# A change to a kernel

A Trainium2 kernel in Tile for eight cores. Each change is traced through the code before it is run; then its result is given, and at the end why.

## The inputs

From the reference program:

~~~python
kernel_name = 'mk_macaron_d1_jaxref_r8_a2d548'
~~~

The reference program's inputs, by name, type and shape, before any split over the cores:

~~~text
L0_attn_x: bfloat16 [16, 256, 128]
L0_attn_ln_w: bfloat16 [128]
L0_attn_ln_b: bfloat16 [128]
L0_attn_wq: bfloat16 [16, 128, 8]
L0_attn_wk: bfloat16 [16, 128, 8]
L0_attn_wv: bfloat16 [16, 128, 8]
L0_attn_wo: bfloat16 [128, 128]
L0_ffn_ln1_weight: bfloat16 [128]
L0_ffn_ln1_bias: bfloat16 [128]
L0_ffn_ln2_weight: bfloat16 [128]
L0_ffn_ln2_bias: bfloat16 [128]
L0_ffn_qkv_weight: bfloat16 [256, 128]
L0_ffn_proj_weight: bfloat16 [128, 128]
L0_ffn_router_weight: bfloat16 [128, 8]
L0_ffn_moe_w1: bfloat16 [8, 128, 512]
L0_ffn_moe_w2: bfloat16 [8, 512, 128]
~~~

## The kernel

This version passes the check below.

~~~python
import numpy as np
import ml_dtypes
from contextlib import ExitStack
from concourse import bass, mybir
BF = mybir.dt.bfloat16
F32 = mybir.dt.float32
I32 = mybir.dt.int32
ALU = mybir.AluOpType
ACTF = mybir.ActivationFunctionType
AX = mybir.AxisListType
ET = mybir.EngineType
GROUPS = [list(range(8))]
EPS = 1e-5
NEG = -1.0e9
ISQ8 = 1.0 / (8.0 ** 0.5)
CAP = 1280.0
LO, HI = 1.0e-15, 1.0e15
LNEXP = "natural_log_exp_and_others"
def input_shard_spec():
    return {"L0_attn_x": (None, ("core_a", "core_b", "hbm"), None)}
class K:
    pass
def bc(ap, axis, n):
    u = ap.unsqueeze(axis)
    shape = list(u.shape)
    shape[axis] = n
    return u.broadcast_to(shape)
def const_table():
    p = np.arange(128)
    f = np.arange(128)
    cols = {}
    cols["ident"] = (f[None] == p[:, None])
    cols["kmask"] = ((f[None] >> 4) == ((p[:, None] >> 3) & 7))
    cols["vmask"] = ((f[None, :64] >> 3) == (p[:, None] >> 4))
    cols["cneg"] = np.where(f[None, :16] < (p[:, None] & 15), NEG, 0.0)
    cols["rmask"] = (f[None, :4] == (p[:, None] >> 5))
    i, r4, b8 = p >> 5, (p >> 3) & 3, p & 7
    t = 32 * r4 + 4 * b8 + i
    cols["tri"] = (t[:, None] <= t[None, :])
    cols["lt"] = ((f[None] >> 3) == (p[:, None] >> 3)) & (f[None] > p[:, None])
    cols["ssum"] = (f[None, :16] == (p[:, None] >> 3))
    cols["ga"] = ((f[None] >> 3) > (p[:, None] & 15))
    cols["gb"] = ((f[None] >> 3) == (p[:, None] & 15))
    cols["ones"] = np.ones((128, 1))
    cols["cm"] = (f[None, :8] > (p[:, None] >> 4))
    off, o = {}, 0
    for n, a in cols.items():
        off[n] = (o, o + a.shape[1])
        o += a.shape[1]
    return np.concatenate([np.asarray(a, np.float32) for a in cols.values()], 1).astype(ml_dtypes.bfloat16), off
def setup(k):
    nc, cp, ins = k.nc, k.const, k.ins
    tab, off = const_table()
    dram = nc.inline_tensor(tab, name="ctab")
    xt = k.work.tile([128, 4, 128], BF, name="xt")
    qk = cp.tile([128, 2, 128], BF, name="qkraw")
    ct = cp.tile([128, tab.shape[1]], BF, name="ctab_sb")
    lnb = cp.tile([128, 6], BF, name="lnb")
    pw = cp.tile([128, 128], BF, name="pwraw")
    k.wr = cp.tile([128, 8], BF, name="wr")
    k.w1 = cp.tile([128, 8, 512], BF, name="w1")
    k.w2 = cp.tile([128, 8, 4, 128], BF, name="w2")
    names = ["L0_ffn_ln1_weight", "L0_ffn_ln1_bias", "L0_ffn_ln2_weight", "L0_ffn_ln2_bias", "L0_attn_ln_w", "L0_attn_ln_b"]
    def lnload(q, j):
        q.dma_start(out=lnb[:, j : j + 1], in_=ins[names[j]].rearrange("(p o) -> p o", o=1))
    def wload(e):
        nc.sync.dma_start(out=k.w1[:, e : e + 2, :], in_=ins["L0_ffn_moe_w1"][e : e + 2].rearrange("e h f -> h e f"))
        nc.sync.dma_start(out=k.w2[:, e : e + 2, :, :], in_=ins["L0_ffn_moe_w2"][e : e + 2].rearrange("e (t p) h -> p e t h", p=128))
    nc.sync.dma_start(out=xt[:].rearrange("p a b -> p (a b)"), in_=ins["L0_attn_x"].rearrange("s (b i) h -> (s b) (i h)", i=4))
    nc.scalar.dma_start(out=ct[:], in_=dram[:, :])
    for n, (a, b) in off.items():
        setattr(k, n, ct[:, a:b])
    nc.sync.dma_start(out=qk[:], in_=ins["L0_ffn_qkv_weight"].rearrange("(a p) h -> p a h", p=128))
    lnload(nc.sync, 0)
    lnload(nc.sync, 1)
    nc.sync.dma_start(out=pw[:], in_=ins["L0_ffn_proj_weight"][:, :])
    wload(0)
    lnload(nc.sync, 2)
    lnload(nc.sync, 3)
    nc.sync.dma_start(out=k.wr[:], in_=ins["L0_ffn_router_weight"][:, :])
    for e in (2, 4, 6):
        wload(e)
    k.awo = cp.tile([128, 128], BF, name="awo")
    nc.sync.dma_start(out=k.awo[:], in_=ins["L0_attn_wo"][:, :])
    lnload(nc.sync, 4)
    lnload(nc.sync, 5)
    k.aw = []
    for n in ["L0_attn_wq", "L0_attn_wk", "L0_attn_wv"]:
        t = cp.tile([128, 16, 8], BF, name=n + "_s")
        nc.sync.dma_start(out=t[:], in_=ins[n].rearrange("h p e -> p h e"))
        k.aw.append(t[:].rearrange("p h e -> p (h e)"))
    k.wqm = cp.tile([128, 4, 128], BF, name="wqm")
    nc.gpsimd.memset(k.wqm[:], 0.0)
    k.wsrc = cp.tile([128, 512], BF, name="wsrc")
    nc.vector.memset(k.wsrc[:], 0.0)
    warm(k, 4, 8)
    k.ok = cp.tile([128, 12], F32, name="ok")
    k.eps = cp.tile([128, 6], F32, name="epsc")
    nc.vector.memset(k.eps[:, 0:1], EPS)
    nc.vector.memset(k.eps[:, 1:2], EPS * EPS)
    nc.vector.memset(k.eps[:, 2:6], -0.5)
    nc.scalar.preload_act_table_set(LNEXP)
    k.lnv = cp.tile([128, 6], F32, name="lnv")
    nc.gpsimd.tensor_copy(k.lnv[:, 0:2], lnb[:, 0:2])
    k.wqkv = cp.tile([128, 4, 64], BF, name="wqkv")
    def early():
        for a in range(2):
            pt = k.bank(6 + a, [128, 128], BF, "wt")
            nc.tensor.transpose(pt[:], qk[:, a, :], k.ident)
            nc.vector.tensor_copy(
                k.wqkv[:, :, 32 * a : 32 * a + 32].rearrange("p x (v d) -> p v x d", v=4),
                pt[:].rearrange("p (v x d) -> p v x d", v=4, x=4),
            )
    def late():
        nc.gpsimd.tensor_copy(k.lnv[:, 2:6], lnb[:, 2:6])
        k.wp = cp.tile([128, 2, 128], BF, name="wp")
        pwp = cp.tile([128, 2, 64], BF, name="pwperm")
        nc.gpsimd.tensor_copy(pwp[:].rearrange("p j (v d) -> p j v d", v=8), pw[:].rearrange("p (v j d) -> p j v d", v=8, j=2))
        pt = k.bank(4, [128, 2, 128], BF, "wt")
        for j in range(2):
            for p in range(2):
                nc.tensor.transpose(pt[64 * p : 64 * p + 64, j, :], pwp[:, j, :], k.ident)
        nc.scalar.copy(k.wp[:], pt[:])
        cmf = cp.tile([128, 1], F32, name="cmf")
        nc.gpsimd.tensor_copy(cmf[:], k.cm[:, bass.ds(k.pid, 1)])
        k.cmf = cmf
    def late2():
        k.gmat = cp.tile([128, 128], BF, name="gmat")
        nc.vector.scalar_tensor_tensor(k.gmat[:], k.gb, k.cmf[:], k.ga, ALU.mult, ALU.add)
        for hh in range(4):
            o = k.wqm[:, hh, :].rearrange("p (g x e) -> p g x e", x=4, e=8)[:, :, hh, :]
            nc.vector.tensor_copy(o, k.aw[0].rearrange("p (g x e) -> p g x e", x=4, e=8)[:, :, hh, :])
    k.early, k.late, k.late2 = early, late, late2
    return xt
def warm(k, bank, n, cols=512, src=None):
    if k.safe:
        return
    t = k.bank(bank, [128, 512], F32, "warm")
    for _ in range(n):
        k.nc.tensor.matmul(t[:, 0:cols], k.wsrc[:, 0:128], (k.wsrc if src is None else src)[:, 0:cols], start=True, stop=True)
def affine_evac(k, dst, src, col, on_act):
    w, b = k.lnv[:, col : col + 1], k.lnv[:, col + 1 : col + 2]
    if on_act:
        k.nc.scalar.activation(dst, src, ACTF.Identity, bias=b, scale=w)
    else:
        k.nc.vector.tensor_scalar(dst, src, w, b, ALU.mult, ALU.add)
class LayerNorm:
    def __init__(self, k, src, mv, n, fused, name):
        self.k, self.src, self.mv, self.n, self.j = k, src, mv, n, 1 if fused else 0
        self.st = k.small.tile([128, 4, 6], F32, name=name + "st", tag="st")
        self.rr = k.small.tile([128, 4], F32, name=name + "rr", tag="rr")
    def stats(self, q):
        V = self.k.nc.vector
        for i in (2 * q, 2 * q + 1):
            V.bn_stats(self.st[:, i, :], self.src[i])
        for i in (2 * q, 2 * q + 1):
            V.bn_aggr(self.mv[:, i, :], self.st[:, i, :])
    def rstd(self, q):
        A, rr, j = self.k.nc.scalar, self.rr[:, 2 * q : 2 * q + 2], self.j
        A.activation(rr, self.mv[:, 2 * q : 2 * q + 2, 1], ACTF.Ln, bias=self.k.eps[:, j : j + 1], scale=(1.0 + EPS) if j else 1.0)
        A.activation(rr, rr, ACTF.Exp, scale=-0.5)
    def norm(self, i):
        self.k.nc.vector.tensor_scalar(self.n[:, i, :], self.src[i], self.mv[:, i, 0:1], self.rr[:, i : i + 1], ALU.subtract, ALU.mult)
def rstd0(k, mv):
    r0 = k.small.tile([128, 4], F32, name="r0", tag="r0")
    k.nc.gpsimd.tensor_scalar(r0[:], mv[:, :, 1], EPS, None, ALU.add)
    k.nc.gpsimd.tensor_tensor(r0[:], r0[:], k.eps[:, 2:6], ALU.pow)
    return r0
def neg_row_max(k, kx, qt):
    nc, wk = k.nc, k.work
    nm = wk.tile([128, 2, 2, 128], BF, name="nm", tag="nm")
    for p in range(2):
        sS = k.bank(4 + p, [128, 2, 128], F32, "sS")
        nc.tensor.matmul(sS[:], k.cmS, bc(k.ident, 1, 2), start=True, stop=False)
        for b in range(8):
            nc.tensor.matmul(
                sS[32 * (b % 4) : 32 * (b % 4) + 32, b // 4, :],
                qt[64 * p : 64 * p + 64, b].rearrange("h j s -> h (j s)"),
                kx[64 * p : 64 * p + 64, b].rearrange("h a t -> h (a t)"),
                start=False, stop=(b >= 4), tile_position=(64 * p, 32 * (b % 4)),
            )
        mx = k.small.tile([128, 2, 8], F32, name="mx", tag="mx")
        nc.vector.tensor_reduce(mx[:], sS[:].rearrange("h g (a t) -> h g a t", a=8), AX.X, ALU.max)
        for g in range(2):
            nc.vector.tensor_scalar(nm[:, p, g, :].rearrange("h (a t) -> h a t", a=8), bc(mx[:, g, :], 2, 16), -1.0, None, ALU.mult)
    return nm
def check(k, rl, col):
    t = k.small.tile(list(rl.shape), F32, name="ck", tag="ck%d" % rl.shape[1])
    k.nc.vector.tensor_scalar(t[:], rl, LO, 1.0, ALU.is_gt, ALU.min, accum_out=k.ok[:, col : col + 1])
    k.nc.vector.tensor_scalar(t[:], rl, HI, 1.0, ALU.is_lt, ALU.min, accum_out=k.ok[:, col + 1 : col + 2])
def ffn(k, xs, tag, send, early=None, late=None, late2=None, tail=None):
    nc, wk = k.nc, k.work
    V, A, G, T = nc.vector, nc.scalar, nc.gpsimd, nc.tensor
    mv = k.small.tile([128, 4, 2], F32, name="mv", tag="mv")
    n = wk.tile([128, 4, 128], BF, name="n", tag="n")
    if tag == "2":
        warm(k, 5, 9)
    ln = LayerNorm(k, xs, mv, n, True, "l0")
    ln.stats(0)
    ln.rstd(0)
    ln.stats(1)
    if early is not None:
        early()
    ln.norm(0)
    ln.norm(1)
    ln.rstd(1)
    ln.norm(2)
    ln.norm(3)
    warm(k, 5, 2)
    lts = []
    for q in range(2):
        pt = k.bank(q, [128, 2, 128], BF, "pt")
        for p in range(2):
            T.transpose(pt[:, p, :], n[:, 2 * q + p, :], k.ident)
        lt = wk.tile([128, 2, 8, 16], BF, name="ltr", tag="ltr%d" % q)
        affine_evac(k, lt[:], pt[:].rearrange("h p (s b) -> h p b s", b=8), 0, True)
        lts.append(lt)
        if q == 0:
            warm(k, 6, 1, 256)
    km = bc(k.kmask.rearrange("h (a t) -> h a t", t=16), 1, 8)
    cm = bc(bc(k.cneg, 1, 2), 1, 8)
    kvs, qts, kxs, sTs = [], [], [], {}
    for q in range(2):
        kvX = k.bank(2 + q, [128, 2, 128], F32, "kvX")
        qY = k.bank(4 + q, [128, 2, 128], F32, "qY")
        for x in range(2):
            for p in range(2):
                T.matmul(kvX[64 * p : 64 * p + 64, x, :], k.wqkv[:, 2 + x, :], lts[q][:, p].rearrange("h b s -> h (b s)"), start=True, stop=True)
        for x in range(2):
            for p in range(2):
                T.matmul(qY[64 * p : 64 * p + 64, x, :], k.wqkv[:, x, :], lts[q][:, p].rearrange("h b s -> h (b s)"), start=True, stop=True)
        kv = wk.tile([128, 2, 8, 16], BF, name="kv", tag="kv%d" % q)
        kvo = kv[:].rearrange("h x b t -> h x (b t)")
        if q == 0:
            V.tensor_copy(kvo, kvX[:])
        else:
            A.copy(kvo, kvX[:])
        qt = wk.tile([128, 8, 2, 16], BF, name="qt", tag="qt%d" % q)
        A.activation(qt[:].rearrange("h b j s -> h j b s"), qY[:].rearrange("h j (b s) -> h j b s", s=16), ACTF.Copy, scale=ISQ8)
        kx = wk.tile([128, 8, 8, 16], BF, name="kx", tag="kx%d" % q)
        V.tensor_tensor(kx[:], bc(kv[:, 0], 2, 8), km, ALU.mult)
        kvs.append(kv)
        qts.append(qt)
        kxs.append(kx)
    for q, p in ((0, 0), (0, 1), (1, 0), (1, 1)):
        sTs[q, p] = k.bank((6 + p) if q == 0 else p, [128, 8, 32], F32, "sT")
        T.matmul(sTs[q, p][:], k.ident, cm, start=True, stop=False)
    r0 = rstd0(k, mv)
    h = wk.tile([128, 4, 128], BF, name="h", tag="h")
    for i in range(4):
        G.tensor_scalar(h[:, i, :], xs[i], mv[:, i, 0:1], r0[:, i : i + 1], ALU.subtract, ALU.mult)
    pTs, vxts = [], []
    for q in range(2):
        kx = kxs[q]
        pT = wk.tile([128, 2, 8, 32], BF, name="pT", tag="pT%d" % q)
        if k.safe:
            nm = neg_row_max(k, kx, qts[q])
        for p in range(2):
            sT = sTs[q, p]
            for b in range(8):
                T.matmul(
                    sT[:, b, :],
                    kx[64 * p : 64 * p + 64, b].rearrange("h a t -> h (a t)"),
                    qts[q][64 * p : 64 * p + 64, b].rearrange("h j s -> h (j s)"),
                    start=False, stop=(b == 7 and not k.safe),
                )
            if k.safe:
                for g in range(2):
                    T.matmul(sT[:, 4 * g : 4 * g + 4, :], nm[:, p, g, :], k.ident, start=False, stop=(g == 1))
            A.activation(pT[:, p], sT[:], ACTF.Exp)
        pTs.append(pT)
    if late is not None:
        late()
    for q in range(2):
        vxt = wk.tile([128, 8, 8, 16], BF, name="vxt", tag="vxt%d" % q)
        V.tensor_tensor(vxt[:], bc(kvs[q][:, 1], 2, 8), km, ALU.mult)
        vxts.append(vxt)
    psls, psos, rls, ots = [], [], [], []
    vxs = []
    psvs = []
    for q in range(2):
        psv = k.bank(2 + q, [128, 8, 128], BF, "psv")
        psl = k.bank(5 if q == 0 else 7, [128, 8, 32], F32, "psl")
        for b in range(8):
            T.transpose(psv[:, b, :], vxts[q][:, b].rearrange("h a t -> h (a t)"), k.ident)
        for p in range(2):
            T.matmul(psl[64 * p : 64 * p + 64], k.vmask, pTs[q][:, p], start=True, stop=True)
        rl = wk.tile([128, 8, 32], F32, name="rl", tag="rl%d" % q)
        A.activation(rl[:], psl[:], ACTF.Ln)
        A.activation(rl[:], rl[:], ACTF.Exp, scale=-1.0)
        vx = wk.tile([128, 8, 128], BF, name="vx", tag="vx%d" % q)
        V.tensor_copy(vx[:], psv[:])
        rls.append(rl)
        vxs.append(vx)
    psps = [None] * 4
    def hres(i):
        psps[i] = k.bank(i, [128, 128], F32, "psp")
        T.matmul(psps[i][:], k.ident, h[:, i, :], start=True, stop=False)
    for q in range(2):
        pso = k.bank(4 if q == 0 else 6, [128, 8, 32], F32, "pso")
        for p in range(2):
            for b in range(8):
                T.matmul(pso[64 * p : 64 * p + 64, b, :], vxs[q][:, b, 64 * p : 64 * p + 64], pTs[q][:, p, b, :], start=True, stop=True)
        ot = wk.tile([128, 32, 8], BF, name="ot", tag="ot%d" % q)
        V.tensor_tensor(ot[:].rearrange("h m b -> h b m"), pso[:], rls[q][:], ALU.mult)
        ots.append(ot)
    for i in range(4):
        hres(i)
    for q in range(2):
        for p in range(2):
            i = 2 * q + p
            for j in range(2):
                T.matmul(
                    psps[i][:],
                    ots[q][64 * p : 64 * p + 64, 16 * j : 16 * j + 16, :].rearrange("h s b -> h (s b)"),
                    k.wp[64 * p : 64 * p + 64, j, :],
                    start=False, stop=(j == 1),
                )
    src2 = [t[:] for t in psps]
    mv2 = k.small.tile([128, 4, 2], F32, name="mv2", tag="mv")
    n2 = wk.tile([128, 4, 128], BF, name="n2", tag="n")
    p1s, acts, held = {}, {}, []
    lg = k.small.tile([128, 4, 8], F32, name="lg", tag="lg")
    acc = wk.tile([128, 4, 128], F32, name="acc", tag="acc")
    pr = []
    def width(it):
        return 256 if it < 8 else 128
    def tiles(it):
        return (0, 1) if it < 8 else (it // 8 + 1,)
    def h1(it):
        e, w = it % 8, width(it)
        b = (6, 4, 2)[it] if it < 3 else (6 if it % 2 else 4) if it < 8 else 4 + it % 4
        p1s[it] = k.bank(b, [128, 4, w], F32, "p1")
        x = xTs[0] if it < 8 else xTs[1][:, 0:128] if it < 16 else xTs[1][:, 128:256]
        for ft in range(4):
            T.matmul(p1s[it][:, ft, :], k.w1[:, e, 128 * ft : 128 * ft + 128], x, start=True, stop=True)
    def gelu(it):
        acts[it] = k.actp.tile([128, 4, width(it)], BF, name="act", tag="act%d" % width(it))
        A.activation(acts[it][:], p1s[it][:], ACTF.Gelu)
    def residual(q):
        for i in (2 * q, 2 * q + 1):
            V.scalar_tensor_tensor(acc[:, i, :], psps[i][:], 0.5, xs[i], ALU.mult, ALU.add)
    pys, outs = {}, [wk.tile([128, 2, 128], BF, name="xo", tag="xo%s%d" % (tag, q)) for q in range(2)]
    def ymm(it):
        e, m = it % 8, len(tiles(it))
        if it < 22:
            if it % 2 == 0:
                pys[it] = k.bank(1 + (it // 2) % 3, [128, 2 * m, 128], F32, "py")
            py = [pys[it - it % 2][:, m * (it % 2) + p, :] for p in range(m)]
        else:
            py = [k.bank(3 if it == 22 else 0, [128, 128], F32, "py")[:]]
        for p in range(m):
            for ft in range(4):
                T.matmul(py[p], acts[it][:, ft, 128 * p : 128 * p + 128], k.w2[:, e, ft, :], start=(ft == 0), stop=(ft == 3))
        return py
    xTq = [wk.tile([128, 2, 128], BF, name="xT", tag="xT%d" % q) for q in range(2)]
    xTs = [t[:].rearrange("h a b -> h (a b)") for t in xTq]
    def after(q):
        pt2 = k.bank(5 if q == 0 else 0, [128, 2, 128], BF, "pt2")
        if q == 0:
            pt3 = k.bank(4, [128, 128], BF, "pt2")
            p1s[0] = k.bank(6, [128, 4, 256], F32, "p1")
            ln2.norm(0)
            T.transpose(pt2[:, 0, :], n2[:, 0, :], k.ident)
            ln2.norm(1)
            T.transpose(pt3[:], n2[:, 1, :], k.ident)
            for p in range(2):
                affine_evac(k, xTq[0][:, p, :], pt2[:, 0, :] if p == 0 else pt3[:], 2, False)
                for ft in range(4):
                    T.matmul(p1s[0][:, ft, 128 * p : 128 * p + 128], k.w1[:, 0, 128 * ft : 128 * ft + 128], xTq[0][:, p, :], start=True, stop=True)
            gelu(0)
            h1(1)
            gelu(1)
        else:
            for p in range(2):
                T.transpose(pt2[:, p, :], n2[:, 2 * q + p, :], k.ident)
            affine_evac(k, xTq[q][:], pt2[:], 2, False)
            held.append((0, ymm(0)))
            pr.append(k.bank(0, [128, 4, 8], F32, "pr"))
            for i in range(4):
                T.matmul(pr[0][:, i, :], xTs[i // 2][:, 128 * (i % 2) : 128 * (i % 2) + 128], k.wr[:], start=True, stop=True)
            V.tensor_copy(lg[:], pr[0][:])
    warm(k, 7, 5, 512)
    ln2 = LayerNorm(k, src2, mv2, n2, False, "l2")
    ln2.stats(0)
    ln2.rstd(0)
    ln2.stats(1)
    A.preload_act_table(ACTF.Gelu)
    G.tensor_scalar(ln2.rr[:, 2:4], mv2[:, 2:4, 1], EPS, None, ALU.add)
    G.tensor_tensor(ln2.rr[:, 2:4], ln2.rr[:, 2:4], k.eps[:, 2:4], ALU.pow)
    after(0)
    ln2.norm(2)
    ln2.norm(3)
    residual(1)
    residual(0)
    h1(2)
    gelu(2)
    after(1)
    h1(3)
    gelu(3)
    held.append((1, ymm(1)))
    m8 = k.small.tile([128, 4, 8], F32, name="m8", tag="m8")
    for i in range(4):
        V.max(m8[:, i, :], lg[:, i, :])
    sel = k.small.tile([128, 4, 8], BF, name="sel", tag="sel")
    V.tensor_tensor(sel[:], lg[:], m8[:, :, 1:2].broadcast_to([128, 4, 8]), ALU.is_ge)
    df = k.small.tile([128, 4], F32, name="df", tag="df")
    V.tensor_tensor(df[:], m8[:, :, 0], m8[:, :, 1], ALU.subtract)
    if late2 is not None:
        late2()
    pc = k.bank(0, [128, 8], F32, "pc")
    for i in range(4):
        T.matmul(pc[0:16, :], k.ssum, sel[:, i, :], start=(i == 0), stop=(i == 3))
    cnt = wk.tile([16, 8], BF, name="cnt", tag="cnt")
    V.tensor_copy(cnt[:], pc[0:16, :])
    cnta = wk.tile([128, 8], BF, name="cnta", tag="cnta")
    allgather(k, cnta[:], cnt[:], "R p f -> S (R p) f")
    th = k.small.tile([128, 4], F32, name="th", tag="th")
    A.activation(th[:], df[:], ACTF.Tanh, scale=0.5)
    w2h = k.small.tile([128, 4], F32, name="w2h", tag="w2h")
    V.tensor_scalar(w2h[:], th[:], -0.25, 0.25, ALU.mult, ALU.add)
    V.tensor_scalar(th[:], th[:], 0.5, None, ALU.mult)
    wa = k.small.tile([128, 4, 8], F32, name="wa", tag="wa")
    V.tensor_tensor(wa[:], lg[:], m8[:, :, 0:1].broadcast_to([128, 4, 8]), ALU.is_ge)
    V.tensor_tensor(wa[:], wa[:], bc(th[:], 2, 8), ALU.mult)
    wb = k.small.tile([128, 4, 8], F32, name="wb", tag="wb")
    V.tensor_tensor(wb[:], sel[:], bc(w2h[:], 2, 8), ALU.mult)
    V.tensor_tensor(wa[:], wa[:], wb[:], ALU.add)
    cw = k.small.tile([128, 4, 8], F32, name="cw", tag="cw")
    def weights():
        prk = k.bank(0, [128, 4, 8], F32, "prk")
        for i in range(4):
            T.matmul(prk[:], k.lt, bc(sel[:, i, :], 1, 4), start=(i == 0), stop=False)
            if i < 3:
                T.matmul(prk[:, i + 1 :, :], k.ident, bc(sel[:, i, :], 1, 3 - i), start=False, stop=False)
        T.matmul(prk[:], k.gmat[:], bc(cnta[:], 1, 4), start=False, stop=True)
        V.scalar_tensor_tensor(cw[:].rearrange("p a b -> p (a b)"), prk[:].rearrange("p a b -> p (a b)"), CAP, wa[:].rearrange("p a b -> p (a b)"), ALU.is_lt, ALU.mult)
    def combine(it, py):
        e = it % 8
        for p, i in enumerate(tiles(it)):
            V.scalar_tensor_tensor(outs[i // 2][:, i % 2, :] if e == 7 else acc[:, i, :], py[p], cw[:, i, e : e + 1], acc[:, i, :], ALU.mult, ALU.add)
        if e == 7:
            send(tiles(it), outs[it // 8 if it < 16 else 1])
    ahead = 4
    for it in range(2, 24):
        ready = []
        while ahead < min(24, it + (3 if it < 8 else 4)):
            h1(ahead)
            ready.append(ahead)
            ahead += 1
        held.append((it, ymm(it)))
        for x in ready:
            gelu(x)
        if it == 2:
            weights()
        if it >= 3 and (it % 2 == 1 or it >= 22):
            for x in held:
                combine(*x)
            held = []
        if it in (10, 12) and not k.safe:
            q = it // 2 - 5
            check(k, rls[q][:].rearrange("h b m -> h (b m)"), (0 if tag == "1" else 8) + 2 * q)
        if it == 18 and tail is not None:
            tail()
        if tag == "2" and not k.safe:
            if it == 12:
                bad = k.small.tile([128, 12], BF, name="bad", tag="bad")
                V.tensor_scalar(bad[:], k.ok[:], 0.5, None, ALU.is_lt)
            if it == 16:
                ps = k.bank(0, [16, 12], F32, "ps")
                T.matmul(ps[:], k.ssum, bad[:], start=True, stop=True)
                bsum = wk.tile([16, 12], BF, name="bsum", tag="bsum")
                V.tensor_copy(bsum[:], ps[:])
                bada = wk.tile([128, 12], BF, name="bada", tag="bada")
                allgather(k, bada[:], bsum[:], "R p f -> S (R p) f")
            if it == 23:
                pf = k.bank(1, [1, 12], F32, "pf")
                T.matmul(pf[:], k.ones, bada[:], start=True, stop=True)
                fl = wk.tile([1, 13], F32, name="fl", tag="fl")
                V.tensor_scalar(fl[:, 0:12], pf[:], 0.5, 0.0, ALU.is_gt, ALU.max, accum_out=fl[:, 12:13])
                k.flag = wk.tile([1, 1], I32, name="flag")
                V.tensor_copy(k.flag[:], fl[:, 12:13])
    A.preload_act_table_set(LNEXP)
class AttentionState:
    pass
def attention_begin(k, rows):
    a = AttentionState()
    a.pairs = [t[:] for t in rows]
    a.xs = [t[:, p, :] for t in rows for p in range(2)]
    a.mv = k.small.tile([128, 4, 2], F32, name="mva", tag="mva")
    a.n = k.work.tile([128, 4, 128], BF, name="na", tag="na")
    a.ln = LayerNorm(k, a.xs, a.mv, a.n, True, "la")
    a.ln.stats(0)
    k.attn = a
def attention(k, send):
    nc, wk = k.nc, k.work
    V, A, G, T = nc.vector, nc.scalar, nc.gpsimd, nc.tensor
    xs, mv, n, ln, pairs = k.attn.xs, k.attn.mv, k.attn.n, k.attn.ln, k.attn.pairs
    vas = []
    for s in range(2):
        va = wk.tile([128, 2, 16, 9], BF, name="va", tag="va%d" % s)
        G.memset(va[:, :, :, 8:9], 1.0)
        vas.append(va)
    warm(k, 5, 8)
    lts = []
    def turn(a):
        pt = k.bank(a, [128, 2, 128], BF, "pta")
        for i2 in range(2):
            T.transpose(pt[:, i2, :], n[:, 2 * a + i2, :], k.ident)
        lt = wk.tile([128, 4, 2, 32], BF, name="lta", tag="ltr%d" % a)
        affine_evac(k, lt[:].rearrange("h x i c -> h i x c"), pt[:].rearrange("h i (x c) -> h i x c", c=32), 4, a == 0)
        lts.append(lt[:].rearrange("h x i c -> h x (i c)"))
    pk = k.bank(4, [128, 2, 2, 2, 64], F32, "pk")
    pqs = {}
    def queries(s, a):
        if a == 0:
            pqs[s] = [k.bank(b, [128, 2, 2, 2, 64], F32, "pq") for b in ((2, 3) if s == 0 else (1, 0))]
        for hh in range(4):
            T.matmul(pqs[s][hh // 2][:, hh % 2, :, a, :], k.wqm[:, hh, :], lts[a][:, 2 * s : 2 * s + 2, :], start=True, stop=True)
    def keys(s, a):
        T.matmul(pk[:, s, :, a, :], k.aw[1], lts[a][:, 2 * s : 2 * s + 2, :], start=True, stop=True)
    kTs = [wk.tile([128, 256], BF, name="kT", tag="kT%d" % s) for s in range(2)]
    qx0 = [wk.tile([128, 2, 512], BF, name="qx", tag="qx%d" % s) for s in range(2)]
    kms = [wk.tile([128, 4, 256], BF, name="kmr", tag="kmr%d" % s) for s in range(2)]
    qxs = [qx[:].rearrange("h x c -> h (x c)").rearrange("h (n c) -> h n c", n=4) for qx in qx0]
    f1 = lambda ap: ap.rearrange("h s t a c -> h (s t a c)")
    def kmask(u):
        s, r = u // 4, u % 4
        if u:
            V.tensor_scalar(kms[s][:, r, :], kTs[s][:], k.rmask[:, r : r + 1], None, ALU.mult)
    def evac(a):
        A.copy(kTs[0][:].rearrange("h (t a c) -> h t a c", t=2, a=2)[:, :, a, :], pk[:, 0, :, a, :])
        for j in range(2):
            o = qx0[0][:, j, :].rearrange("h (m a c) -> h m a c", a=2, c=64)[:, :, a, :]
            i = pqs[0][j][:].rearrange("h s t a c -> h (s t) a c")[:, :, a, :]
            if j == 0:
                V.tensor_scalar(o, i, ISQ8, None, ALU.mult)
            else:
                A.activation(o, i, ACTF.Copy, scale=ISQ8)
    ln.rstd(0)
    ln.norm(0)
    ln.norm(1)
    turn(0)
    warm(k, 6, 2)
    ln.stats(1)
    ln.rstd(1)
    keys(0, 0)
    queries(0, 0)
    evac(0)
    ln.norm(2)
    ln.norm(3)
    warm(k, 6, 3)
    turn(1)
    keys(0, 1)
    queries(0, 1)
    evac(1)
    for a in range(2):
        queries(1, a)
    for a in range(2):
        keys(1, a)
    kmask(1)
    V.tensor_scalar(qx0[1][:, 0, :], f1(pqs[1][0][:]), ISQ8, None, ALU.mult)
    A.activation(qx0[1][:, 1, :], f1(pqs[1][1][:]), ACTF.Copy, scale=ISQ8)
    A.copy(kTs[1][:], pk[:, 1].rearrange("h t a c -> h (t a c)"))
    kmask(2)
    kmask(3)
    def values():
        pv = k.bank(3, [128, 4, 128], F32, "pv")
        for t in range(4):
            for a in range(2):
                T.matmul(pv[64 * a : 64 * a + 64, t, :], lts[a][:, t, :], k.aw[2], start=True, stop=True)
        for s in range(2):
            V.tensor_copy(vas[s][:, :, :, 0:8], pv[:, 2 * s : 2 * s + 2].rearrange("p t (h d) -> p t h d", d=8))
    r0 = rstd0(k, mv)
    res = wk.tile([128, 4, 128], BF, name="res", tag="h")
    for i in range(4):
        G.tensor_scalar(res[:, i, :], xs[i], mv[:, i, 0:1], r0[:, i : i + 1], ALU.subtract, ALU.mult)
    ot = wk.tile([128, 4, 2, 2, 32], BF, name="ota", tag="ota")
    tri = bc(k.tri, 1, 4)
    pos = {}
    def pob(u):
        if u == 7 and not k.safe:
            if 2 not in pos:
                pos[2] = k.bank(3, [128, 2, 4, 9], F32, "po")
            return pos[2], 12
        s = u // 4
        if s not in pos:
            pos[s] = k.bank(3 + s, [128, 2, 16, 9], F32, "po")
        return pos[s], 0
    ons = [wk.tile([128, 2, 16, 8], BF, name="on", tag="on%d" % s) for s in range(2)]
    rls = [wk.tile([128, 2, 16], F32, name="rla", tag="rla%d" % s) for s in range(2)]
    es = {}
    if k.safe:
        mxa = wk.tile([128, 4, 16], F32, name="mxa", tag="mxa")
        for s in range(2):
            for r in range(4):
                ro = slice(32 * r, 32 * r + 32)
                for t in range(2):
                    nk = 128 * (t + 1)
                    pM = k.bank(5 if (r + t) % 2 == 0 else 0, [128, 4, 256], F32, "pM")
                    for hh in range(4):
                        T.matmul(pM[:, hh, 0:nk], qxs[s][ro, hh, 128 * t : 128 * t + 128], kTs[s][ro, 0:nk], start=(hh % 2 == 0), stop=False, tile_position=(32 * r, 0))
                        T.matmul(pM[:, hh, nk - 128 : nk], k.trm[:], k.ident, start=False, stop=(hh % 2 == 1))
                    V.tensor_reduce(mxa[:, 2 * s + t, 4 * r : 4 * r + 4], pM[:, :, 0:nk], AX.X, ALU.max)
        nma = wk.tile([128, 4, 16], BF, name="nma", tag="nma")
        V.tensor_scalar(nma[:], mxa[:], -1.0, None, ALU.mult)
    def shift(u, pS):
        s, r = u // 4, u % 4
        for hh in range(4):
            T.matmul(pS[:, 256 * hh : 256 * hh + 128], k.ident, k.trm[:], start=False, stop=False)
            for t in range(2):
                neg = nma[:, 2 * s + t, 4 * r + hh : 4 * r + hh + 1].broadcast_to([128, 128])
                T.matmul(pS[:, 256 * hh + 128 * t : 256 * hh + 128 * t + 128], neg, k.ident, start=False, stop=(t == 1 and hh % 2 == 1))
        for hh in range(4):
            neg = nma[:, 2 * s + 1, 4 * r + hh : 4 * r + hh + 1].broadcast_to([128, 128])
            T.matmul(pS[:, 1024 + 128 * hh : 1152 + 128 * hh], k.ident, k.trm[:], start=False, stop=False)
            T.matmul(pS[:, 1024 + 128 * hh : 1152 + 128 * hh], neg, k.ident, start=False, stop=(hh == 3))
    def scores(u):
        s, r = u // 4, u % 4
        qx = qxs[s]
        pS = k.bank(5 if u % 2 == 0 else 0, [128, 1536], F32, "pS")
        if u == 0:
            lhs, rhs, tp = kTs[s][0:32, :], qx[0:32], dict(tile_position=(0, 0))
        else:
            lhs, rhs, tp = kms[s][:, r, :], qx, {}
        for h2 in range(2):
            T.matmul(pS[:, 512 * h2 : 512 * h2 + 512].rearrange("p (h c) -> p h c", h=2), lhs[:, 0:128], rhs[:, 2 * h2 : 2 * h2 + 2, :], start=True, stop=not k.safe, **tp)
        T.matmul(pS[:, 1024:1536].rearrange("p (h c) -> p h c", h=4), lhs[:, 128:256], rhs[:, :, 128:256], start=True, stop=not k.safe, **tp)
        if k.safe:
            shift(u, pS)
        ex = k.expp.tile([128, 1536], BF, name="ex", tag="ex")
        eA = ex[:, 0:1024].rearrange("p (h c) -> p h c", h=4)
        if u == 7:
            pA = pS[:, 0:1024].rearrange("p (h c) -> p h c", h=4)
            A.activation(eA[:, :, 0:128], pA[:, :, 0:128], ACTF.Exp)
            A.activation(ex[:, 1024:1536], pS[:, 1024:1536], ACTF.Exp)
            A.activation(eA[:, :, 128:256], pA[:, :, 128:256], ACTF.Exp)
        else:
            A.activation(ex[:], pS[:], ACTF.Exp)
        eB = ex[:, 1024:1536].rearrange("p (h c) -> p h c", h=4)
        es[u] = (eA, eB)
    def masks(u):
        eA, eB = es[u]
        V.tensor_tensor(eA[:, :, 0:128], eA[:, :, 0:128], tri, ALU.mult)
        V.tensor_tensor(eB, eB, tri, ALU.mult)
    def pvmm(u):
        s, r = u // 4, u % 4
        eA, eB = es[u]
        (po, h0), va = pob(u), vas[s]
        for hh in range(4):
            hd = 4 * r + hh
            T.matmul(po[:, 0, hd - h0, :], eA[:, hh, 0:128], va[:, 0, hd, :], start=True, stop=True)
        for hh in range(4):
            hd = 4 * r + hh
            T.matmul(po[:, 1, hd - h0, :], eB[:, hh, :], va[:, 1, hd, :], start=True, stop=False)
            T.matmul(po[:, 1, hd - h0, :], eA[:, hh, 128:256], va[:, 0, hd, :], start=False, stop=True)
    def normalise(s, u, a, b, mid=None):
        po, h0 = pob(u)
        V.reciprocal(rls[s][:, :, a:b], po[:, :, a - h0 : b - h0, 8])
        if mid is not None:
            mid()
        V.tensor_tensor(ons[s][:, :, a:b, :], po[:, :, a - h0 : b - h0, 0:8], bc(rls[s][:, :, a:b], 3, 8), ALU.mult)
    def flip(s):
        pt2 = k.bank(3 if s == 0 else 5, [128, 2, 128], BF, "pto")
        for t in range(2):
            T.transpose(pt2[:, t, :], ons[s][:, t].rearrange("p h d -> p (h d)"), k.ident)
        return pt2
    pt2s = []
    def finish(s):
        pt2 = pt2s.pop() if pt2s else flip(s)
        V.tensor_copy(ot[:, :, s, :, :].rearrange("p i t c -> p t i c"), pt2[:].rearrange("p t (i c) -> p t i c", i=4))
    pws = []
    def residual(x):
        pws.append(k.bank(6 + x, [128, 2, 128], F32, "pwo"))
        T.matmul(pws[x][:], k.ident, pairs[x], start=True, stop=False)
        T.matmul(pws[x][:], k.ident, res[:, 2 * x : 2 * x + 2, :], start=False, stop=False)
    scores(0)
    values()
    scores(1)
    for u in range(8):
        if u < 6:
            scores(u + 2)
        masks(u)
        if u < 4:
            kmask(u + 4)
        if u == 7:
            warm(k, 5, 1)
        if u == 5:
            pt2s.append(flip(0))
        pvmm(u)
        if u == 4:
            normalise(0, 0, 0, 16)
        if u == 5:
            residual(0)
            residual(1)
    normalise(1, 4, 0, 12, lambda: finish(0))
    normalise(1, 7, 12, 16)
    warm(k, 0, 4, 256)
    finish(1)
    x2s = []
    for x in range(2):
        for i in range(2):
            T.matmul(pws[x][:, i, :], ot[:, 2 * x + i].rearrange("p s t c -> p (s t c)"), k.awo[:], start=False, stop=(i == 1))
        x2 = wk.tile([128, 2, 128], BF, name="x2", tag="x2s%d" % x)
        (V.tensor_copy if x == 0 else A.copy)(x2[:], pws[x][:])
        x2s.append(x2)
    send(x2s)
    if not k.safe:
        for s in range(2):
            check(k, rls[s][:].rearrange("p a b -> p (a b)"), 4 + 2 * s)
def allgather(k, dst, src, pattern, sizes=None):
    with k.tc.collective(replica_groups=GROUPS, shared_outs=[dst], sems=1) as cc:
        (recv,) = cc.sems
        inc = cc.remote_dma_broadcast_einops(dst, src, remote_sem=recv, repeat=pattern, sizes=sizes)
        cc.wait_inc(recv, inc, acquire=[dst])
def alltoall(k, moves, pattern):
    with k.tc.collective(replica_groups=GROUPS, shared_outs=[d for _, d in moves], sems=len(moves)) as cc:
        incs = [cc.remote_dma_broadcast_einops(d, s, remote_sem=r, rearrange=pattern, sizes={"b": 8}) for r, (s, d) in zip(cc.sems, moves)]
        for r, inc, (_, d) in zip(cc.sems, incs, moves):
            cc.wait_inc(r, inc, acquire=[d])
def layers(k, xt, out, hooks):
    nc, tc = k.nc, k.tc
    f2 = lambda ap: ap.rearrange("p a b -> p (a b)")
    tiles = lambda ts: [t[:, p, :] for t in ts for p in range(2)]
    rows = [k.work.tile([128, 2, 128], BF, name="x1r", tag="x1r%d" % q) for q in range(2)]
    back = [k.work.tile([128, 2, 128], BF, name="x2r", tag="x2r%d" % q) for q in range(2)]
    def part(t, i):
        return f2(t[:]) if len(i) == 2 else t[:, i[0] % 2, :]
    def to_rows(i, t):
        alltoall(k, [(part(t, i), part(rows[i[0] // 2], i))], "R (S s b) f -> S (s R b) f")
    def to_columns(ts):
        alltoall(k, [(f2(t[:]), f2(back[q][:])) for q, t in enumerate(ts)], "R (s S b) f -> S (R s b) f")
    ov = out.rearrange("s (r b q f) h -> q (s r) b (f h)", r=8, b=8, q=2)
    every = [k.work.tile([128, 8, 256], BF, name="every", tag="every%d" % q) for q in range(2)]
    def store(i, t):
        q = i[0] // 2
        o = every[q][:] if len(i) == 2 else every[q][:, :, 128 * (i[0] % 2) : 128 * (i[0] % 2) + 128]
        allgather(k, o, part(t, i), "R (s b) f -> S (s R) b f", sizes={"b": 8})
        if i[0] == 0:
            nc.sync.dma_start(out=ov[q], in_=every[q][:])
        elif i[0] == 3:
            nc.sync.dma_start(out=ov[q, :, 0:4], in_=every[q][:, 0:4])
            nc.scalar.dma_start(out=ov[q, :, 4:8], in_=every[q][:, 4:8])
    ffn(k, [xt[:, i, :] for i in range(4)], "1", to_rows, *hooks, tail=lambda: attention_begin(k, rows))
    attention(k, to_columns)
    ffn(k, tiles(back), "2", store)
def kernel(tc, ins, outs):
    nc = tc.nc
    k = K()
    k.nc, k.tc, k.ins = nc, tc, ins
    out = outs[0]
    with ExitStack() as es:
        k.const = es.enter_context(tc.sbuf_pool(name="const", bufs=1))
        k.work = es.enter_context(tc.sbuf_pool(name="work", bufs=1))
        k.small = es.enter_context(tc.sbuf_pool(name="small", bufs=2))
        k.actp = es.enter_context(tc.sbuf_pool(name="actp", bufs=7))
        k.expp = es.enter_context(tc.sbuf_pool(name="expp", bufs=4))
        k.psum = es.enter_context(tc.psum_pool(name="psum", bufs=1))
        k.nb = 0
        def bank(b, shape, dt, name):
            k.nb += 1
            return k.psum.tile(shape, dt, name="%s_%d" % (name, k.nb), offset=2048 * b)
        k.bank = bank
        k.pid = nc.gpsimd.partition_id()
        k.safe = False
        with tc.manual_schedule(engines={ET.PE, ET.Activation, ET.DVE}):
            xt = setup(k)
            layers(k, xt, out, (k.early, k.late, k.late2))
        rerun = nc.values_load(k.flag[0:1, 0:1], min_val=0, max_val=1)
        with tc.If(rerun > 0):
            k.safe = True
            k.cmS = k.const.tile([128, 8, 16], BF, name="cmS")
            nc.vector.tensor_copy(k.cmS[:], bc(k.cneg, 1, 8))
            k.cmS = k.cmS[:].rearrange("p a s -> p (a s)")
            k.trm = k.const.tile([128, 128], BF, name="trm")
            nc.vector.tensor_scalar(k.trm[:], k.tri, -NEG, NEG, ALU.mult, ALU.add)
            layers(k, xt, out, (None, None, None))
~~~

## The check

Each version is built for the chip and then run in the instruction-level simulator with its race detector on. The run must end, and the outputs must be finite and agree with the reference within bounds. A version can fail by a data race, a semaphore race, a deadlock, NaN or inf, wrong values, a read of memory that it has not written, or a refusal by the build. The simulator fills memory that was never written with NaN and refuses most reads of bytes that still belong to an earlier tile. Tile gives a tile its slot at its first write; tiles of one tag take their slots in the order in which the code first writes them, while other ready work may be reordered; a deadlock over slots is found when the kernel is built.

## Change 1, to the kernel above

~~~diff
--- before.py
+++ after.py
@@ -14,7 +14,7 @@
 NEG = -1.0e9
 ISQ8 = 1.0 / (8.0 ** 0.5)
 CAP = 1280.0
-LO, HI = 1.0e-15, 1.0e15
+LO, HI, LOGHI = 1.0e-15, 1.0e15, 34.5
 LNEXP = "natural_log_exp_and_others"
 def input_shard_spec():
     return {"L0_attn_x": (None, ("core_a", "core_b", "hbm"), None)}
@@ -94,7 +94,8 @@
     k.wsrc = cp.tile([128, 512], BF, name="wsrc")
     nc.vector.memset(k.wsrc[:], 0.0)
     warm(k, 4, 8)
-    k.ok = cp.tile([128, 12], F32, name="ok")
+    k.ok = cp.tile([128, 8], F32, name="ok")
+    k.lm = cp.tile([128, 4], F32, name="lm")
     k.eps = cp.tile([128, 6], F32, name="epsc")
     nc.vector.memset(k.eps[:, 0:1], EPS)
     nc.vector.memset(k.eps[:, 1:2], EPS * EPS)
@@ -188,6 +189,9 @@
     t = k.small.tile(list(rl.shape), F32, name="ck", tag="ck%d" % rl.shape[1])
     k.nc.vector.tensor_scalar(t[:], rl, LO, 1.0, ALU.is_gt, ALU.min, accum_out=k.ok[:, col : col + 1])
     k.nc.vector.tensor_scalar(t[:], rl, HI, 1.0, ALU.is_lt, ALU.min, accum_out=k.ok[:, col + 1 : col + 2])
+def check_log(k, ll, col):
+    t = k.small.tile(list(ll.shape), F32, name="ckl", tag="ckl")
+    k.nc.gpsimd.tensor_scalar(t[:], ll, 0.0, 0.0, ALU.abs_max, ALU.max, accum_out=k.lm[:, col : col + 1])
 def ffn(k, xs, tag, send, early=None, late=None, late2=None, tail=None):
     nc, wk = k.nc, k.work
     V, A, G, T = nc.vector, nc.scalar, nc.gpsimd, nc.tensor
@@ -276,8 +280,7 @@
         V.tensor_tensor(vxt[:], bc(kvs[q][:, 1], 2, 8), km, ALU.mult)
         vxts.append(vxt)
     psls, psos, rls, ots = [], [], [], []
-    vxs = []
-    psvs = []
+    vxs, lls = [], []
     for q in range(2):
         psv = k.bank(2 + q, [128, 8, 128], BF, "psv")
         psl = k.bank(5 if q == 0 else 7, [128, 8, 32], F32, "psl")
@@ -285,9 +288,11 @@
             T.transpose(psv[:, b, :], vxts[q][:, b].rearrange("h a t -> h (a t)"), k.ident)
         for p in range(2):
             T.matmul(psl[64 * p : 64 * p + 64], k.vmask, pTs[q][:, p], start=True, stop=True)
+        ll = wk.tile([128, 8, 32], F32, name="ll", tag="ll%d" % q)
         rl = wk.tile([128, 8, 32], F32, name="rl", tag="rl%d" % q)
-        A.activation(rl[:], psl[:], ACTF.Ln)
-        A.activation(rl[:], rl[:], ACTF.Exp, scale=-1.0)
+        A.activation(ll[:], psl[:], ACTF.Ln)
+        A.activation(rl[:], ll[:], ACTF.Exp, scale=-1.0)
+        lls.append(ll)
         vx = wk.tile([128, 8, 128], BF, name="vx", tag="vx%d" % q)
         V.tensor_copy(vx[:], psv[:])
         rls.append(rl)
@@ -343,12 +348,12 @@
     pys, outs = {}, [wk.tile([128, 2, 128], BF, name="xo", tag="xo%s%d" % (tag, q)) for q in range(2)]
     def ymm(it):
         e, m = it % 8, len(tiles(it))
-        if it < 22:
+        if it < 20:
             if it % 2 == 0:
                 pys[it] = k.bank(1 + (it // 2) % 3, [128, 2 * m, 128], F32, "py")
             py = [pys[it - it % 2][:, m * (it % 2) + p, :] for p in range(m)]
         else:
-            py = [k.bank(3 if it == 22 else 0, [128, 128], F32, "py")[:]]
+            py = [k.bank((2, 0, 3, 2)[it - 20], [128, 128], F32, "py")[:]]
         for p in range(m):
             for ft in range(4):
                 T.matmul(py[p], acts[it][:, ft, 128 * p : 128 * p + 128], k.w2[:, e, ft, :], start=(ft == 0), stop=(ft == 3))
@@ -453,68 +458,83 @@
             gelu(x)
         if it == 2:
             weights()
-        if it >= 3 and (it % 2 == 1 or it >= 22):
+        if it >= 3 and (it % 2 == 1 or it >= 20):
             for x in held:
                 combine(*x)
             held = []
-        if it in (10, 12) and not k.safe:
-            q = it // 2 - 5
-            check(k, rls[q][:].rearrange("h b m -> h (b m)"), (0 if tag == "1" else 8) + 2 * q)
-        if it == 18 and tail is not None:
-            tail()
+        if it in (4, 6) and not k.safe:
+            q = it // 2 - 2
+            check_log(k, lls[q][:].rearrange("h b m -> h (b m)"), (0 if tag == "1" else 2) + q)
+        if tail is not None:
+            tail(it)
         if tag == "2" and not k.safe:
-            if it == 12:
-                bad = k.small.tile([128, 12], BF, name="bad", tag="bad")
+            if it == 8:
+                V.tensor_scalar(k.ok[:, 0:4], k.lm[:], LOGHI, None, ALU.is_lt)
+                bad = k.small.tile([128, 8], BF, name="bad", tag="bad")
                 V.tensor_scalar(bad[:], k.ok[:], 0.5, None, ALU.is_lt)
-            if it == 16:
-                ps = k.bank(0, [16, 12], F32, "ps")
+            if it == 9:
+                ps = k.bank(0, [16, 8], F32, "ps")
                 T.matmul(ps[:], k.ssum, bad[:], start=True, stop=True)
-                bsum = wk.tile([16, 12], BF, name="bsum", tag="bsum")
+                bsum = wk.tile([16, 8], BF, name="bsum", tag="bsum")
                 V.tensor_copy(bsum[:], ps[:])
-                bada = wk.tile([128, 12], BF, name="bada", tag="bada")
+                bada = wk.tile([128, 8], BF, name="bada", tag="bada")
                 allgather(k, bada[:], bsum[:], "R p f -> S (R p) f")
-            if it == 23:
-                pf = k.bank(1, [1, 12], F32, "pf")
+            if it == 18:
+                pf = k.bank(0, [1, 8], F32, "pf")
                 T.matmul(pf[:], k.ones, bada[:], start=True, stop=True)
-                fl = wk.tile([1, 13], F32, name="fl", tag="fl")
-                V.tensor_scalar(fl[:, 0:12], pf[:], 0.5, 0.0, ALU.is_gt, ALU.max, accum_out=fl[:, 12:13])
+                fl = wk.tile([1, 9], F32, name="fl", tag="fl")
+                V.tensor_scalar(fl[:, 0:8], pf[:], 0.5, 0.0, ALU.is_gt, ALU.max, accum_out=fl[:, 8:9])
                 k.flag = wk.tile([1, 1], I32, name="flag")
-                V.tensor_copy(k.flag[:], fl[:, 12:13])
+                V.tensor_copy(k.flag[:], fl[:, 8:9])
     A.preload_act_table_set(LNEXP)
 class AttentionState:
-    pass
-def attention_begin(k, rows):
-    a = AttentionState()
-    a.pairs = [t[:] for t in rows]
-    a.xs = [t[:, p, :] for t in rows for p in range(2)]
-    a.mv = k.small.tile([128, 4, 2], F32, name="mva", tag="mva")
-    a.n = k.work.tile([128, 4, 128], BF, name="na", tag="na")
-    a.ln = LayerNorm(k, a.xs, a.mv, a.n, True, "la")
-    a.ln.stats(0)
-    k.attn = a
-def attention(k, send):
+    def __init__(self, k, rows):
+        self.k, self.pairs = k, [t[:] for t in rows]
+        self.xs = [t[:, p, :] for t in rows for p in range(2)]
+        self.mv = k.small.tile([128, 4, 2], F32, name="mva", tag="mva")
+        self.n = k.work.tile([128, 4, 128], BF, name="na", tag="na")
+        self.st = k.small.tile([128, 4, 6], F32, name="sta", tag="st")
+        self.rr = k.small.tile([128, 4], F32, name="rra", tag="rr")
+    def stats(self, tiles):
+        V = self.k.nc.vector
+        for i in tiles:
+            V.bn_stats(self.st[:, i, :], self.xs[i])
+        for i in tiles:
+            V.bn_aggr(self.mv[:, i, :], self.st[:, i, :])
+    def norm(self, i):
+        self.k.nc.vector.tensor_scalar(self.n[:, i, :], self.xs[i], self.mv[:, i, 0:1], self.rr[:, i : i + 1], ALU.subtract, ALU.mult)
+    def during(self, it):
+        G, rr = self.k.nc.gpsimd, self.rr
+        if it == 18:
+            self.stats((0, 1))
+        if it == 20:
+            self.stats((2,))
+            G.tensor_scalar(rr[:, 0:3], self.mv[:, 0:3, 1], 1.0 + EPS, EPS * EPS, ALU.mult, ALU.add)
+            G.tensor_tensor(rr[:, 0:3], rr[:, 0:3], self.k.eps[:, 2:5], ALU.pow)
+        if it == 22:
+            self.norm(0)
+            self.norm(1)
+def attention(k, at, send):
     nc, wk = k.nc, k.work
     V, A, G, T = nc.vector, nc.scalar, nc.gpsimd, nc.tensor
-    xs, mv, n, ln, pairs = k.attn.xs, k.attn.mv, k.attn.n, k.attn.ln, k.attn.pairs
+    xs, mv, n, pairs = at.xs, at.mv, at.n, at.pairs
     vas = []
     for s in range(2):
         va = wk.tile([128, 2, 16, 9], BF, name="va", tag="va%d" % s)
         G.memset(va[:, :, :, 8:9], 1.0)
         vas.append(va)
-    warm(k, 5, 8)
-    lts = []
-    def turn(a):
-        pt = k.bank(a, [128, 2, 128], BF, "pta")
-        for i2 in range(2):
-            T.transpose(pt[:, i2, :], n[:, 2 * a + i2, :], k.ident)
-        lt = wk.tile([128, 4, 2, 32], BF, name="lta", tag="ltr%d" % a)
-        affine_evac(k, lt[:].rearrange("h x i c -> h i x c"), pt[:].rearrange("h i (x c) -> h i x c", c=32), 4, a == 0)
-        lts.append(lt[:].rearrange("h x i c -> h x (i c)"))
+    ltt = [wk.tile([128, 4, 2, 32], BF, name="lta", tag="ltr%d" % a) for a in range(2)]
+    lts = [t[:].rearrange("h x i c -> h x (i c)") for t in ltt]
+    pts = [k.bank(1 - a, [128, 2, 128], BF, "pta") for a in range(2)]
+    def turn(a, i0, i1):
+        for i2 in range(i0, i1):
+            T.transpose(pts[a][:, i2, :], n[:, 2 * a + i2, :], k.ident)
+        affine_evac(k, ltt[a][:, :, i0:i1].rearrange("h x i c -> h i x c"), pts[a][:, i0:i1].rearrange("h i (x c) -> h i x c", c=32), 4, False)
     pk = k.bank(4, [128, 2, 2, 2, 64], F32, "pk")
     pqs = {}
     def queries(s, a):
         if a == 0:
-            pqs[s] = [k.bank(b, [128, 2, 2, 2, 64], F32, "pq") for b in ((2, 3) if s == 0 else (1, 0))]
+            pqs[s] = [k.bank(b, [128, 2, 2, 2, 64], F32, "pq") for b in ((5, 6) if s == 0 else (1, 2))]
         for hh in range(4):
             T.matmul(pqs[s][hh // 2][:, hh % 2, :, a, :], k.wqm[:, hh, :], lts[a][:, 2 * s : 2 * s + 2, :], start=True, stop=True)
     def keys(s, a):
@@ -537,20 +557,19 @@
                 V.tensor_scalar(o, i, ISQ8, None, ALU.mult)
             else:
                 A.activation(o, i, ACTF.Copy, scale=ISQ8)
-    ln.rstd(0)
-    ln.norm(0)
-    ln.norm(1)
-    turn(0)
-    warm(k, 6, 2)
-    ln.stats(1)
-    ln.rstd(1)
+    turn(0, 0, 2)
+    at.norm(2)
+    warm(k, 7, 2)
     keys(0, 0)
     queries(0, 0)
     evac(0)
-    ln.norm(2)
-    ln.norm(3)
-    warm(k, 6, 3)
-    turn(1)
+    turn(1, 0, 1)
+    warm(k, 7, 6)
+    at.stats((3,))
+    A.activation(at.rr[:, 3:4], mv[:, 3:4, 1], ACTF.Ln, bias=k.eps[:, 1:2], scale=1.0 + EPS)
+    A.activation(at.rr[:, 3:4], at.rr[:, 3:4], ACTF.Exp, scale=-0.5)
+    at.norm(3)
+    turn(1, 1, 2)
     keys(0, 1)
     queries(0, 1)
     evac(1)
@@ -741,8 +760,9 @@
         elif i[0] == 3:
             nc.sync.dma_start(out=ov[q, :, 0:4], in_=every[q][:, 0:4])
             nc.scalar.dma_start(out=ov[q, :, 4:8], in_=every[q][:, 4:8])
-    ffn(k, [xt[:, i, :] for i in range(4)], "1", to_rows, *hooks, tail=lambda: attention_begin(k, rows))
-    attention(k, to_columns)
+    at = AttentionState(k, rows)
+    ffn(k, [xt[:, i, :] for i in range(4)], "1", to_rows, *hooks, tail=at.during)
+    attention(k, at, to_columns)
     ffn(k, tiles(back), "2", store)
 def kernel(tc, ins, outs):
     nc = tc.nc
~~~

### Trace

1. The hunks, in order.
 - Constants: `LOGHI = 34.5` is added.
 - Setup: `k.ok` shrinks from 12 to 8 columns, and `k.lm` [128,4] F32 is new.
 - `check_log`: a GpSimd `tensor_scalar` with `accum_out`, tag `ckl`.
 - ffn softmax: new tiles `ll`, tags `ll0`/`ll1`.
 - `ymm`: paired banks for `it < 20`, then banks 2, 0, 3, 2.
 - Main loop: combine on every trip from 20, `check_log` at 4 and 6, `tail(it)` on every trip, flag work at 8, 9 and 18.
 - `AttentionState`: owns `mva`, `na`, `st`, `rr`; `during` works at 18, 20 and 22.
 - `attention`: `pts` in banks 1 and 0, `pqs` in banks 5, 6 and then 1, 2, `turn` split in parts, warm in bank 7.
 - `layers`: `at` is built before ffn 1.

2. Columns of `ok`. Do the writes cover all 8? `check_log` writes `lm` column `(0 if tag == "1" else 2) + q`: 0, 1 in ffn 1 and 2, 3 in ffn 2. At `it == 8` of ffn 2, `V.tensor_scalar(k.ok[:, 0:4], k.lm[:], LOGHI, ...)` fills 0 to 3. Attention's `check(..., 4 + 2 * s)` writes 4, 5 and 6, 7. All eight exist before `bad` reads them. The `lm` writes at trips 4 and 6 are on GpSimd and the read is on DVE, a tile dependency that gets a semaphore. `fl` is [1,9] with the maximum in column 8, and `k.flag` reads 8:9. Closed.

3. Meaning of the log test. `rl = exp(-ll)`, so `|ll| < 34.5` corresponds to `rl` within about 1e-15 to 1e15 (ln 1e15 is 34.54). `abs_max` with 0 gives the magnitude, and `max` both combines with 0.0 and reduces, the same form as the `is_gt, ALU.max` line of `fl`. A healthy run gives `ok` = 1, `bad` = 0 and flag 0. Values hold.

4. Is that instruction legal on GpSimd? Its operands are `ll` (SBUF F32), `t` (SBUF F32) and `k.lm` (SBUF F32), so no PSUM is touched, and the Trainium skill's rule that GpSimd cannot access PSUM is kept. The Trainium skill, in its VectorE scalar operand notes, describes the accumulator as part of the DVE; for GpSimd it does not say whether `tensor_scalar` may carry an accumulator output. The existing GpSimd lines use `tensor_scalar` without it. No printed line rejects it and none proves it. It stays as an open risk of a build refusal.

5. `ll` lifetime. The `Ln` pass writes `ll`, `Exp` reads it into `rl`, and GpSimd reads `ll` at trips 4 and 6. The tag has one slot; ffn 2's `ll` is first written after ffn 1's loop, and that write waits for the earlier tile's release. The GpSimd read needs nothing from ffn 2, so no cycle arises. Space: two 1 KiB tiles are added, while `ckl` at 2 × 1 KiB replaces `ck256` of the same size. Growth is small.

6. Banks of `ymm`. At `it` = 14 the bank is 1 + 7 % 3 = 2, combined at 15. At 16 it is 3, combined at 17. At 18 it is 1, combined with 19 at trip 19. At 20 it is bank 2 (free since 15), combined at once because `it >= 20`. At 21 it is bank 0; its earlier users in the main loop are `prk` (trip 2), `ps` (trip 9) and `pf` (trip 18), each read out in its own trip. At 22 it is bank 3 (free since 17), and at 23 bank 2 (free since 20). Could an odd trip from 20 on index `pys[20]`? `ymm(21)` takes the else branch, so no missing key. `h1` from 8 on uses banks 4 to 7, clear of these.

7. Flag timing. `bad` at 8, `ps` and the allgather at 9, `pf` at 18. The gather lies between the stores at 7 and 15 on every core, in the same order. Does the shorter distance to the store at 7 let semaphores mix? Each `allgather` opens its own `collective` with `sems=1` and waits `wait_inc(recv, inc, acquire=[dst])`; the destinations differ (`every`, `bada`). The `cnta` gather and the store at 7 already have this form. No shared wait is visible.

8. Arrival of rows. `to_rows` runs for tiles (0,1) at `it` 7, for (2,) at 15 and for (3,) at 23. `during(18)` reads tiles 0, 1; `during(20)` reads tile 2; both were sent earlier. Tile 3 is read by `at.stats((3,))` in attention, after the send at 23. Could early reading of `rows[1][:, 0]` clash with the remote write of `rows[1][:, 1]`? The bytes are disjoint, and the DVE read at trip 20 precedes the trip 23 send without depending on it. Neither race nor cycle.

9. Statistics. `during(20)` calculates `var * (1 + EPS) + EPS²`, then power -0.5 with `k.eps[:, 2:5]`, three columns of -0.5. The former route was `Ln` with `bias=eps[:, 1:2]`, scale 1 + EPS, then `Exp` at -0.5: the same value. Column 3 keeps that route, with `LNEXP` preloaded at the end of ffn. Norms 0 and 1 at trip 22, norm 2 after `turn(0, 0, 2)` and norm 3 after its `rr` all follow their writers. `rstd0(k, mv)` comes after all four `mv` entries.

10. Tags with early `tile()` calls. `at.st` and `at.rr` are requested before ffn's own, but first written at 18 and 20. Order in `st`: l0, l2, sta, in two slots; sta takes the slot of l0, whose reads are over. `rr` is alike. The views `self.xs` are symbolic before the write. `ltr0`/`ltr1` are first rewritten in `turn`, after ffn's last reads. Closed.

11. Attention banks. `pts[0]` is bank 1 (free after trip 19) and `pts[1]` bank 0 (free after combine 21). `pqs[0]` takes 5, 6, where `p1` of 21 and 22 were consumed by gelu. Warm takes 7 after gelu 23. `pk` takes 4. `queries(1, 0)` takes 1 and 2: `pts[0]` was evacuated in `turn(0, 0, 2)`, and `py` 23 was combined. `pv` takes 3. `scores(0)` takes 5 to 7 after `evac(1)`; `scores(1)` takes 0 to 2 after the `qx0[1]` reads and the last read of `pts[1]`. The manual order contains no inversion.

12. `pts[1]` is written in two parts with a DVE read between. The second transpose targets `[:, 1, :]` in the same bank. The Trainium skill states that a transpose clears bits, not data, and overwrites; each half has an even count and aligned words, so half 0 survives, and it was read already. The PE write against the DVE read is ordered by the same-bank tracking.

13. Rerun branch. It is built with `k.safe`; warm is skipped, and `pM` in banks 5,6 and 0,1 comes in the code after `pqs` and `pts` are consumed. `lls` is written but not checked there. No stale name remains: `ln`, `k.attn` and `psvs` have no users left.

14. Weighing. Banks, tags, arrival and arithmetic close. The riskiest new access is the GpSimd `accum_out=k.lm[...]`; its read is covered by the tile dependency at `it == 8`, and only its acceptance by the build stays unproven. A pass is the likelier forecast, with a build refusal next.

Verdict before the run: it passes the check (chance of passing: 69 in 100).

### Result

The version was refused by the build.

~~~text
AssertionError: tensor_scalar on nc.gpsimd: op0=abs_max and op1=max must each be one of bypass, add, subtract, mult, max, min, is_equal, is_gt, is_ge, is_le, is_lt, the Pool engine's TENSOR_SCALAR op set (neuron-cc: NCC_IXCG966 "Instruction engine check failed (Pool)"; a bit-vector op pair is a Vector-engine-only form there, NCC_IBIR766). not_equal and the bit-vector ops run on nc.vector.tensor_scalar; divide, pow, mod and abs_max on neither engine's tensor_scalar
~~~

## Trying a fix

The build refuses the `nc.gpsimd.tensor_scalar` in the new `check_log`: op0 is `ALU.abs_max`, outside the Pool op set that the message lists; its op1, `max`, is in the set. Step 4 doubted only the accumulator output. Moving the line to `nc.vector` would not help, since the message excludes `abs_max` there too. No other printed `tensor_scalar` uses it, and `pow` stands only in `tensor_tensor`. A repair must test the magnitude of `ll` with accepted ops and still flag NaN. |ll| < 34.5 equals ll * ll < 1190.25, so GpSimd squares with `tensor_tensor`, and DVE runs one `is_lt`, `min` pass accumulating into `k.ok`, the form of `check`. That also avoids an unproven Pool accumulator, and a false comparison survives the `min` where a `max` might lose a NaN. `k.lm` becomes needless.

~~~diff
--- before.py
+++ after.py
@@ -96,5 +96,4 @@
     warm(k, 4, 8)
     k.ok = cp.tile([128, 8], F32, name="ok")
-    k.lm = cp.tile([128, 4], F32, name="lm")
     k.eps = cp.tile([128, 6], F32, name="epsc")
     nc.vector.memset(k.eps[:, 0:1], EPS)
@@ -192,5 +191,6 @@
 def check_log(k, ll, col):
     t = k.small.tile(list(ll.shape), F32, name="ckl", tag="ckl")
-    k.nc.gpsimd.tensor_scalar(t[:], ll, 0.0, 0.0, ALU.abs_max, ALU.max, accum_out=k.lm[:, col : col + 1])
+    k.nc.gpsimd.tensor_tensor(t[:], ll, ll, ALU.mult)
+    k.nc.vector.tensor_scalar(t[:], t[:], LOGHI * LOGHI, 1.0, ALU.is_lt, ALU.min, accum_out=k.ok[:, col : col + 1])
 def ffn(k, xs, tag, send, early=None, late=None, late2=None, tail=None):
     nc, wk = k.nc, k.work
@@ -470,5 +470,4 @@
         if tag == "2" and not k.safe:
             if it == 8:
-                V.tensor_scalar(k.ok[:, 0:4], k.lm[:], LOGHI, None, ALU.is_lt)
                 bad = k.small.tile([128, 8], BF, name="bad", tag="bad")
                 V.tensor_scalar(bad[:], k.ok[:], 0.5, None, ALU.is_lt)
~~~

The refused op is gone, and both replacements use forms of the kernel: a GpSimd `tensor_tensor` on F32 and the accumulating DVE comparison. Columns 0 to 3 of `k.ok` are written at trips 4 and 6 of both ffns, before `bad` at trip 8. DVE now waits for GpSimd's square, which needs only the early `ll`, so no cycle arises. Space shrinks by `lm`. What remains is a fault elsewhere in the large change, in banks or collectives, that the refusal hid. Chance of passing: 80 in 100.

The patched version passed the check.

The run confirms that the square on GpSimd and the comparison on DVE are accepted and that the whole patched version passes; it was not run on a chip. The patch cures the fault for the check. It gives up the reduction on GpSimd and the single threshold pass at trip 8: DVE now waits for the square at trips 4 and 6. Loss of NaN in a `max` stays untested.

## Why change 1 failed

The rule is the one in the build's message: each op of a GpSimd `tensor_scalar` must belong to the Pool engine's set. Before the change these lines were safe because the GpSimd `tensor_scalar` calls used `add`, `subtract` and `mult` alone, and the range test ran on Vector with `is_gt` or `is_lt` and `min`. Whether Pool would accept an `accum_out` with legal ops is not run.

On a chip. The build refuses this version, so no program exists and nothing reaches a chip.

The trace in hindsight. Step 4 went wrong. It tested the operands' memories and wondered about `accum_out`, but never asked whether `ALU.abs_max` is an op that Pool's `tensor_scalar` takes. Step 3 had already taken the op's arithmetic as given: "`abs_max` with 0 gives the magnitude". The line itself showed that the op was new to the kernel: every other GpSimd `tensor_scalar` uses `add`, `mult` or `subtract`, and no other instruction on any engine uses `abs_max`. That marks the op as the unproven part, though the exact list is in the message only. The trace did name a build refusal on this instruction as the open risk, but for another reason.

Step 3 also likened the pair to "the same form as the `is_gt, ALU.max` line of `fl`". That line runs on Vector and has `is_gt` as op0, so it vouches for neither the engine nor `abs_max`. The patched version keeps the schedule, bank and tag changes of steps 6 to 12.

To carry over. When a change adds a GpSimd `tensor_scalar`, check op0 and op1 each against the Pool op set, separately from operand memory and `accum_out`; an ALU op that nothing else in the kernel uses, such as `abs_max` here, is not vouched for by neighbouring instructions.
